# A change to a kernel

A Trainium2 kernel in Tile for eight cores. Each change is traced through the code before it is run; then its result is given, and at the end why.

## The inputs

From the reference program:

~~~python
kernel_name = 'mk_macaron_d1_jaxref_r4_9fc58e'
_drawn_inputs = setup_float32
def setup_float32(seed: int=0):
    np.random.seed(seed)
    _w = jnp.asarray
    def _L0_attn_setup():
        import math
        import jax, jax.numpy as jnp
        import numpy as np
        N_HEAD = 16
        X_INT = -100.0
        Y_INT = 1.0
        POWER = 2
        DIVISOR = 1000.0
        def polymax(x):
            m = Y_INT / X_INT
            lin_cond = (x >= X_INT) & (x <= 0)
            x_lin = jnp.where(lin_cond, x, 0.0)
            lin = jnp.where(lin_cond, m * x_lin + Y_INT, 0.0)
            pos_cond = x > 0
            x_pos = jnp.where(pos_cond, x, 0.0)
            poly = jnp.where(pos_cond, x_pos ** POWER + Y_INT, 0.0)
            return (poly + lin) / DIVISOR
        key = jax.random.key(0)
        k1, k2, k3 = jax.random.split(key, 3)
        B, T, C = (2, 512, 256)
        x = jax.random.normal(k1, (B, T, C), dtype=jnp.float32)
        W_attn = jax.random.normal(k2, (C, 3 * C), dtype=jnp.float32) * (1.0 / math.sqrt(C))
        W_proj = jax.random.normal(k3, (C, C), dtype=jnp.float32) * (1.0 / math.sqrt(C))
        return {'x': x, 'W_attn': W_attn, 'W_proj': W_proj}
    _L0_attn_in = _L0_attn_setup()
    def _L0_ffn_setup():
        import jax, jax.numpy as jnp
        import numpy as np
        key = jax.random.key(0)
        k1, k2, k3, k4, k5 = jax.random.split(key, 5)
        d_in, d_out, r = (256, 256, 32)
        x = jax.random.normal(k1, (8, 2048, d_in), dtype=jnp.float32)
        W = jax.random.normal(k2, (d_out, d_in), dtype=jnp.float32) * (1.0 / np.sqrt(d_in))
        b = jax.random.normal(k3, (d_out,), dtype=jnp.float32) * 0.01
        V_r = jax.random.normal(k4, (d_in, r), dtype=jnp.float32) * (1.0 / np.sqrt(d_in))
        C = jax.random.normal(k5, (d_out, r), dtype=jnp.float32) * (1.0 / np.sqrt(r))
        return {'x': x, 'W': W, 'b': b, 'V_r': V_r, 'C': C}
    _L0_ffn_in = _L0_ffn_setup()
    _d = {'L0_attn_x': _L0_attn_in['x'], 'L0_attn_W_attn': _L0_attn_in['W_attn'], 'L0_attn_W_proj': _L0_attn_in['W_proj'], 'L0_ffn_W': _L0_ffn_in['W'], 'L0_ffn_b': _L0_ffn_in['b'], 'L0_ffn_V_r': _L0_ffn_in['V_r'], 'L0_ffn_C': _L0_ffn_in['C']}
    _x0 = _d['L0_attn_x']
    _d['L0_attn_x'] = jax.random.normal(jax.random.fold_in(jax.random.key(0), 1), (4, 2048, 256), dtype=_x0.dtype)
    del _x0
    return _d
def setup_float32(seed=0):
    import zlib
    import numpy as np
    out = dict(_drawn_inputs(seed))
    spreads = {}
    factors = {'L0_ffn_b': 6.456}
    for name, (base, spread) in spreads.items():
        noise = np.random.default_rng([zlib.crc32(name.encode()), seed]).standard_normal(out[name].shape)
        drawn = base * np.exp(spread * noise) if base else spread * noise
        out[name] = jnp.asarray(drawn.astype(out[name].dtype))
    for name, factor in factors.items():
        out[name] = (out[name] * factor).astype(out[name].dtype)
    return out
def setup_inputs():
    return {k: jnp.asarray(v).astype(jnp.bfloat16) for k, v in setup_float32(0).items()}
~~~

## The kernel

This version passes the check below.

~~~python
import concourse.bass as bass
from concourse import mybir
BF = mybir.dt.bfloat16
F32 = mybir.dt.float32
ALU = mybir.AluOpType
AF = mybir.ActivationFunctionType
ET = mybir.EngineType
P = 128
H = 64
NCH = 8
EPS = 1e-5
GROUPS = [list(range(8))]
QS = 25.0
def input_shard_spec():
    return {"L0_attn_x": (("core_a", "core_b"), None, None)}
def kernel(tc, ins, outs):
    nc = tc.nc
    with tc.sbuf_pool(name="const", bufs=1) as cp:
        bufs = dict(
            ev=[cp.tile([P, 8, 512], BF, name=f"ev{g}") for g in range(4)],
            every=[cp.tile([P, 8, 256], BF, name=f"every{c}") for c in range(NCH)],
        )
        with tc.collective(replica_groups=GROUPS, sems=12,
                           shared_outs=[t[:] for t in bufs["ev"] + bufs["every"]]) as cc:
            body(tc, nc, ins, outs, cp, bufs, cc)
def body(tc, nc, ins, outs, cp, bufs, cc):
    x_in = ins["L0_attn_x"]
    w_attn = ins["L0_attn_W_attn"]
    w_proj = ins["L0_attn_W_proj"]
    w_ffn = ins["L0_ffn_W"]
    b_ffn = ins["L0_ffn_b"]
    v_r = ins["L0_ffn_V_r"]
    c_r = ins["L0_ffn_C"]
    out = outs[0]
    nc.scalar.preload_act_table_set("sqrt_and_others")
    w_sb = cp.tile([P, 2, 256], BF, name="w_sb")
    nc.sync.dma_start(out=w_sb[:], in_=w_ffn[:, :].rearrange("(a p) d -> p a d", p=P))
    vr_sb = cp.tile([P, 2, 32], BF, name="vr_sb")
    nc.sync.dma_start(out=vr_sb[:], in_=v_r[:, :].rearrange("(a p) r -> p a r", p=P))
    pid = nc.sync.partition_id()
    half = pid % 2
    peer = nc.s_assert_within(pid + 1 - 2 * half, 0, 7)
    xv = x_in[:, :, :].rearrange("b (c four p) d -> (b four) p c d", four=4, p=H)
    x_own = cp.tile([P, NCH, 256], BF, name="x_own")
    for g in range(4):
        s = slice(2 * g, 2 * g + 2)
        nc.sync.dma_start(out=x_own[0:H, s, :], in_=xv[bass.ds(half, 1), :, s, :].rearrange("o p c d -> (o p) c d"))
        nc.sync.dma_start(out=x_own[H:P, s, :], in_=xv[bass.ds(3 - half, 1), :, s, :].rearrange("o p c d -> (o p) c d"))
    c_sb = cp.tile([P, 2, 32], BF, name="c_sb")
    nc.scalar.dma_start(out=c_sb[:], in_=c_r[:, :].rearrange("(a p) r -> p a r", p=P))
    b_sb = cp.tile([1, 256], BF, name="b_sb")
    nc.scalar.dma_start(out=b_sb[:], in_=b_ffn[:].rearrange("(o d) -> o d", o=1))
    wkv = cp.tile([P, 2, 512], BF, name="wkv")
    nc.scalar.dma_start(out=wkv[:], in_=w_attn[:, 256:768].rearrange("(a p) d -> p a d", p=P))
    wq_raw = cp.tile([P, 2, 256], BF, name="wq_raw")
    nc.scalar.dma_start(out=wq_raw[:], in_=w_attn[:, 0:256].rearrange("(a p) d -> p a d", p=P))
    ident = cp.tile([P, P], BF, name="ident")
    ones_row = cp.tile([1, P], BF, name="ones_row")
    eps_t = cp.tile([P, 1], F32, name="eps_t")
    gtab = cp.tile([P, 2], F32, name="gtab")
    gate = cp.tile([P, 1], F32, name="gate")
    wp = cp.tile([P, 4, 256], BF, name="wp")
    wq = cp.tile([P, 2, 4, P], BF, name="wq")
    wk = cp.tile([P, 2, 4, P], BF, name="wk")
    aug = cp.tile([P, 4], F32, name="aug")
    aug1 = cp.tile([P, 1], F32, name="aug1")
    bdm = cp.tile([P, 4], F32, name="bdm")
    mlo = cp.tile([P, 1], F32, name="mlo")
    mhi = cp.tile([P, 1], F32, name="mhi")
    glo = cp.tile([P, 1], F32, name="glo")
    ghi = cp.tile([P, 1], F32, name="ghi")
    cmask = cp.tile([P, 2, 4, H], F32, name="cmask")
    nmask = cp.tile([P, 2, 4, H], F32, name="nmask")
    kT = cp.tile([P, 4, 16, P], BF, name="kT")
    qT = cp.tile([P, 4, NCH, P], BF, name="qT")
    kn = cp.tile([P, 4, 16, 32], BF, name="kn")
    vn = cp.tile([P, 16, 256], BF, name="vn")
    x1o = cp.tile([P, NCH, 256], BF, name="x1o")
    sbd = cp.tile([P, NCH, 2, 4, 4, 32], BF, name="sbd")
    U = cp.tile([P, 16, 4, 16], F32, name="U")
    weff = cp.tile([P, 2, 256], BF, name="weff")
    bh = cp.tile([1, 256], BF, name="bh")
    xT1 = [cp.tile([P, 2, 256], BF, name=f"xh2T{g}") for g in range(4)]
    XT = [cp.tile([P, 2, 2, 2, P], BF, name=f"XT{g}") for g in range(4)]
    load = {"act": 0.0, "dve": 0.0, "pool": 0.0}
    with tc.manual_schedule(engines={ET.PE, ET.Activation, ET.DVE, ET.Pool}):
        nc.gpsimd.memset(ident[:].bitcast(F32), 0.0)
        nc.gpsimd.affine_select(out=ident[:], in_=ident[:], pattern=[[-1, P]], compare_op=ALU.not_equal,
                                fill=1.0, base=0, channel_multiplier=1)
        nc.vector.memset(gtab[:, 0:1], 0.0)
        nc.vector.memset(gtab[:, 1:2], 1.0)
        nc.sync.dma_start(out=gate[:], in_=gtab[:, bass.ds(half, 1)])
        nc.vector.memset(eps_t[:], EPS)
        nc.vector.memset(ones_row[:], 1.0)
        nc.vector.memset(mlo[:], 0.0)
        nc.vector.memset(mlo[0:H, :], 1.0)
        nc.vector.memset(wp[:].bitcast(F32), 0.0)
        for hh in range(4):
            nc.sync.dma_start(
                out=wp[32 * hh : 32 * hh + 16, :, :],
                in_=w_proj[:, :].rearrange("(hg hh e) d -> hh e hg d", hg=4, hh=4)[hh],
            )
        nc.vector.memset(wq[:].bitcast(F32), 0.0)
        nc.vector.memset(wk[:].bitcast(F32), 0.0)
        nc.vector.memset(U[:, 0], 0.0)
        def consts_pool():
            nc.gpsimd.memset(aug[:], 0.0)
            nc.gpsimd.affine_select(out=aug[:], in_=aug[:], pattern=[[-32, 4]], compare_op=ALU.not_equal,
                                    fill=1.0, base=-16, channel_multiplier=1)
            nc.gpsimd.memset(bdm[:], -1.0)
            nc.gpsimd.affine_select(out=bdm[:], in_=bdm[:], pattern=[[-32, 4]], compare_op=ALU.is_ge,
                                    fill=0.0, base=0, channel_multiplier=1)
            nc.gpsimd.affine_select(out=bdm[:], in_=bdm[:], pattern=[[32, 4]], compare_op=ALU.is_ge,
                                    fill=0.0, base=31, channel_multiplier=-1)
            for a in range(2):
                nc.gpsimd.tensor_scalar(
                    out=wk[:, a].rearrange("p g (h r) -> p g h r", r=32)[:, :, :, 0:16],
                    in0=wkv[:, a, 0:256].rearrange("p (g h r) -> p g h r", g=4, h=4),
                    scalar1=1.0, scalar2=0.0, op0=ALU.mult, op1=ALU.add)
                nc.gpsimd.tensor_scalar(
                    out=wq[:, a].rearrange("p g (h r) -> p g h r", r=32)[:, :, :, 0:16],
                    in0=wq_raw[:, a].rearrange("p (g h r) -> p g h r", g=4, h=4),
                    scalar1=QS, scalar2=0.0, op0=ALU.mult, op1=ALU.add)
        def consts_pool2():
            nc.gpsimd.memset(kn[:].bitcast(F32)[:, :, :, 8:16], 0.0)
            nc.gpsimd.memset(kn[:, :, :, 16:17], 1.0)
            nc.gpsimd.memset(cmask[:], 1.0)
            nc.gpsimd.affine_select(out=cmask[0:H, 0], in_=cmask[0:H, 0], pattern=[[0, 4], [1, H]], compare_op=ALU.is_ge,
                                    fill=0.0, base=0, channel_multiplier=-1)
            nc.gpsimd.affine_select(out=cmask[:, 1], in_=cmask[:, 1], pattern=[[0, 4], [1, H]], compare_op=ALU.is_ge,
                                    fill=0.0, base=H, channel_multiplier=-1)
            nc.gpsimd.memset(sbd[:].bitcast(F32).rearrange("p c w g h r -> p (c w g h) r")[:, :, 8:16], 0.0)
        def rstd_a(pool, mv, n, tag):
            sd = pool.tile([P, n, 1], F32, name=f"sd_{tag}", tag=f"sd_{tag}")
            nc.scalar.activation(sd[:], mv[:, :, 1:2], AF.Sqrt, bias=eps_t[:])
            return sd
        def rstd_b(pool, mv, sd, n, tag):
            rs = pool.tile([P, n, 1], F32, name=f"rs_{tag}", tag=f"rs_{tag}")
            nc.vector.reciprocal(rs[:], sd[:])
            nm = pool.tile([P, n, 1], F32, name=f"nm_{tag}", tag=f"nm_{tag}")
            nc.vector.scalar_tensor_tensor(out=nm[:], in0=mv[:, :, 0:1], scalar=-1.0, in1=rs[:],
                                           op0=ALU.mult, op1=ALU.mult)
            return rs, nm
        kmap = [0, 1, 2, 3]
        def proj_steps(g, psum):
            steps = []
            def kv_step(u, w):
                b = 4 * g + 2 * u + w
                st = {}
                def pe():
                    st["p"] = ps = psum()
                    for k in range(2):
                        nc.tensor.matmul(ps[:], XT[g][:, k, u, w, :], wkv[:, k, :], start=(k == 0), stop=(k == 1))
                def ev():
                    ps = st["p"]
                    nc.scalar.copy(kn[:, 2 * u + w, :, 0:16], ps[:, 0:256].rearrange("p (h r) -> p h r", h=16))
                    if load["act"] + 0.264 < load["dve"] + 0.331:
                        nc.scalar.copy(vn[:, b, :], ps[:, 256:512])
                        load["act"] += 0.264
                    else:
                        nc.vector.tensor_copy(out=vn[:, b, :], in_=ps[:, 256:512])
                        load["dve"] += 0.331
                    load["act"] += 0.264
                return pe, ev
            def k_step(hg):
                st = {}
                def pe():
                    st["p"] = ps = psum()
                    for k in range(2):
                        nc.tensor.matmul(ps[:], wk[:, k, hg, :], XT[g][:, k].rearrange("p c w i -> p (c w i)"),
                                         start=(k == 0), stop=(k == 1))
                def ev():
                    dst = kT[:, hg, 4 * g : 4 * g + 4, :].rearrange("p b i -> p (b i)")
                    if load["act"] + 0.478 < load["dve"] + 0.598:
                        nc.scalar.copy(dst, st["p"][:])
                        load["act"] += 0.478
                    else:
                        nc.vector.tensor_copy(out=dst, in_=st["p"][:])
                        load["dve"] += 0.598
                return pe, ev
            def q_step(hp):
                st = {}
                def pe():
                    st["p"] = ps = psum()
                    for u in range(2):
                        for k in range(2):
                            nc.tensor.matmul(ps[:, 256 * u : 256 * u + 256], wq[:, k, 2 * hp + u, :], xT1[g][:, k, :],
                                             start=(k == 0), stop=(k == 1), skip_group_check=True)
                def ev():
                    qd = qT[:, 2 * hp : 2 * hp + 2, 2 * g : 2 * g + 2, :].rearrange("p u c i -> p u (c i)")
                    qs = st["p"][:].rearrange("p (u i) -> p u i", u=2)
                    if load["act"] + 0.57 < load["dve"] + 0.6:
                        nc.scalar.activation(qd, qs, AF.Identity, bias=aug1[:])
                        load["act"] += 0.57
                    else:
                        nc.vector.tensor_scalar(out=qd, in0=qs, scalar1=aug1[:], scalar2=None, op0=ALU.add)
                        load["dve"] += 0.6
                return pe, ev
            def state_step(u):
                c = 2 * g + u
                st = {}
                def pe():
                    st["p"] = ps = psum()
                    for w in range(2 if c < NCH - 1 else 1):
                        for hg in range(4):
                            for hh in range(4):
                                h = 4 * hg + hh
                                o = w * 64 + hg * 16
                                nc.tensor.matmul(ps[32 * hh : 32 * hh + 32, o : o + 16], kn[:, 2 * u + w, h, :],
                                                 vn[:, 2 * c + w, 16 * h : 16 * h + 16], start=True, stop=True,
                                                 skip_group_check=True)
                def ev():
                    sp = st["p"][:, 0:128].rearrange("p (w g r) -> p w g r", w=2, g=4)
                    for w in range(2 if c < NCH - 1 else 1):
                        b = 2 * c + w
                        nc.vector.tensor_tensor(out=U[:, b + 1], in0=sp[:, w], in1=U[:, b], op=ALU.add)
                    nc.gpsimd.tensor_tensor(
                        sbd[:, c].rearrange("p w g h r -> p (w g) h r")[:, :, :, 0:16],
                        U[:, 2 * c : 2 * c + 2].rearrange("p w g r -> p (w g) r").unsqueeze(2).to_broadcast([P, 8, 4, 16]),
                        bdm[:].unsqueeze(1).unsqueeze(3).to_broadcast([P, 8, 4, 16]), ALU.mult)
                    load["dve"] += 0.27
                    load["pool"] += 1.0
                return pe, ev
            for u in range(2):
                for w in range(2):
                    steps.append(kv_step(u, w))
            steps += [k_step(hg) for hg in range(4)]
            steps += [q_step(0), q_step(1), state_step(0), state_step(1)]
            return steps
        with tc.sbuf_pool(name="small", bufs=2) as small:
            with tc.sbuf_pool(name="p1", bufs=4) as wp1, tc.psum_pool(name="ps1", bufs=2) as ps1:
                T = [dict() for _ in range(NCH)]
                mv1 = {}
                sd1 = {}
                rn1 = {}
                def weights():
                    nc.scalar.mul(bh[:], b_sb[:], 0.5)
                    rt = ps1.tile([P, 512], BF, name="rt", tag="T")
                    vrT = cp.tile([32, 512], BF, name="vrT")
                    for a in range(2):
                        nc.tensor.transpose(rt[0:32, a * P : a * P + P], vr_sb[:, a, :], ident[:])
                        nc.tensor.transpose(rt[0:32, 256 + a * P : 256 + a * P + P], c_sb[:, a, :], ident[:])
                    nc.scalar.copy(vrT[:], rt[0:32, :])
                    for k in range(2):
                        wps = ps1.tile([P, 256], F32, name="wps", tag="X", bufs=3)
                        for ob in range(2):
                            nc.tensor.matmul(wps[:, ob * P : ob * P + P], w_sb[:, ob, k * P : k * P + P], ident[:],
                                             start=(ob == 0), stop=False, skip_group_check=True)
                        nc.tensor.matmul(wps[:], vrT[:, k * P : k * P + P], vrT[:, 256:512], start=False, stop=True,
                                         skip_group_check=True)
                        nc.scalar.mul(weff[:, k, :], wps[:], 0.5)
                def bn1(t):
                    g = t // 2
                    if t % 2 == 0:
                        mv1[g] = wp1.tile([P, 2, 2], F32, name="mv1")
                    st = wp1.tile([P, 6], F32, name="st")
                    nc.vector.bn_stats(st[:], x_own[:, t, :])
                    nc.vector.bn_aggr(mv1[g][:, t % 2, :], st[:])
                    if t % 2 == 1:
                        sd1[g] = rstd_a(wp1, mv1[g], 2, "a")
                def xh(t):
                    g = t // 2
                    if t % 2 == 0:
                        rn1[g] = rstd_b(wp1, mv1[g], sd1[g], 2, "a")
                    rs, nm = rn1[g]
                    T[t]["xh"] = x = wp1.tile([P, 256], BF, name="xh")
                    nc.gpsimd.tensor_scalar(out=x[:], in0=x_own[:, t, :], scalar1=rs[:, t % 2], scalar2=nm[:, t % 2],
                                            op0=ALU.mult, op1=ALU.add)
                def peA(t):
                    T[t]["X"] = X = ps1.tile([P, 256], F32, name="X", tag="X", bufs=3)
                    nc.tensor.matmul(X[:], ident[:], x_own[:, t, :], start=True, stop=False, skip_group_check=True)
                    nc.tensor.matmul(X[:], ones_row[:], bh[:], start=False, stop=False, skip_group_check=True)
                    Tt = ps1.tile([P, 2, P], BF, name="Tt", tag="T")
                    for k in range(2):
                        nc.tensor.transpose(Tt[:, k, :], T[t]["xh"][:, k * P : k * P + P], ident[:])
                    T[t]["xT"] = xT = wp1.tile([P, 2, P], BF, name="xT")
                    nc.scalar.copy(xT[:], Tt[:])
                def peB(t):
                    X, xT = T[t]["X"], T[t]["xT"]
                    for k in range(2):
                        nc.tensor.matmul(X[:], xT[:, k, :], weff[:, k, :], start=False, stop=(k == 1), skip_group_check=True)
                    nc.scalar.copy(x1o[:, t, :], X[:])
                def bn2(t):
                    st = wp1.tile([P, 6], F32, name="st2")
                    nc.vector.bn_stats(st[:], x1o[:, t, :])
                    T[t]["mv"] = mv = wp1.tile([P, 1, 2], F32, name="mv2")
                    nc.vector.bn_aggr(mv[:, 0, :], st[:])
                    T[t]["sd"] = rstd_a(wp1, mv, 1, "b")
                def xh2(t):
                    rs, nm = rstd_b(wp1, T[t]["mv"], T[t]["sd"], 1, "b")
                    T[t]["xh2"] = x = wp1.tile([P, 256], BF, name="xh2")
                    nc.vector.tensor_scalar(out=x[:], in0=x1o[:, t, :], scalar1=rs[:, 0], scalar2=nm[:, 0],
                                            op0=ALU.mult, op1=ALU.add)
                def peC(t):
                    g = t // 2
                    Tt = ps1.tile([P, 2, P], BF, name="T2", tag="T")
                    for k in range(2):
                        nc.tensor.transpose(Tt[:, k, :], T[t]["xh2"][:, k * P : k * P + P], ident[:])
                    nc.scalar.copy(xT1[g][:, :, (t % 2) * P : (t % 2) * P + P], Tt[:])
                    if t % 2 == 1:
                        send(g)
                def place(g, src, who):
                    for w in range(2):
                        o = H * (w ^ who)
                        nc.sync.dma_start(
                            out=XT[g][:, :, :, w, o : o + H].rearrange("p k c i -> p (k c) i"),
                            in_=src.rearrange("p (kc w i) -> p kc w i", kc=4, w=2)[:, :, w, :])
                def send(g):
                    ev = bufs["ev"][g]
                    inc = cc.remote_dma_broadcast_einops(ev[:], xT1[g][:].rearrange("p k i -> p (k i)"),
                                                         remote_sem=cc.sems[g], repeat="R p f -> S p R f")
                    cc.wait_inc(cc.sems[g], inc, acquire=[ev[:]])
                    place(g, xT1[g][:].rearrange("p k i -> p (k i)"), 0)
                    place(g, ev[:, bass.ds(peer, 1), :].rearrange("p o f -> p (o f)"), 1)
                def ps_proj():
                    return ps1.tile([P, 512], F32, name="pq", tag="Q", bufs=3)
                weights()
                stages = [(0, bn1), (3, xh), (4, peA), (5, peB), (6, bn2), (7, xh2), (8, peC)]
                projq = []
                for k in range(NCH + 9):
                    if k == 1:
                        consts_pool()
                    if k == 3:
                        nc.vector.tensor_reduce(out=aug1[:], in_=aug[:], axis=mybir.AxisListType.X, op=ALU.max)
                        nc.vector.scalar_tensor_tensor(out=bdm[:], in0=aug[:], scalar=1.0001e4, in1=bdm[:],
                                                       op0=ALU.mult, op1=ALU.add)
                        nc.vector.tensor_scalar(out=bdm[:], in0=bdm[:], scalar1=1e4, scalar2=None, op0=ALU.min)
                        nc.vector.tensor_scalar(out=mhi[:], in0=mlo[:], scalar1=-1.0, scalar2=1.0, op0=ALU.mult, op1=ALU.add)
                        nc.vector.scalar_tensor_tensor(out=glo[:], in0=mhi[:], scalar=gate[:], in1=mlo[:],
                                                       op0=ALU.mult, op1=ALU.add)
                        nc.vector.tensor_tensor(out=ghi[:], in0=mlo[:], in1=gate[:], op=ALU.mult)
                        nc.vector.tensor_scalar(out=ghi[:], in0=ghi[:], scalar1=-1.0, scalar2=1.0, op0=ALU.mult, op1=ALU.add)
                    if k == 9:
                        consts_pool2()
                        nc.vector.tensor_scalar(out=cmask[:, 0], in0=cmask[:, 0], scalar1=glo[:], scalar2=None, op0=ALU.mult)
                        nc.vector.tensor_scalar(out=cmask[:, 1], in0=cmask[:, 1], scalar1=ghi[:], scalar2=None, op0=ALU.mult)
                        nc.vector.tensor_scalar(out=nmask[:], in0=cmask[:], scalar1=-1.0, scalar2=None, op0=ALU.mult)
                    for lag, fn in reversed(stages):
                        if 0 <= k - lag < NCH:
                            fn(k - lag)
                for g in range(2):
                    steps = proj_steps(g, ps_proj)
                    prev = None
                    for pe, ev in steps:
                        pe()
                        if prev:
                            prev()
                        prev = ev
                    prev()
            load.update(act=0.0, dve=0.0, pool=0.0)
            with tc.sbuf_pool(name="at", bufs=8) as at, tc.sbuf_pool(name="ep", bufs=2) as ep, \
                    tc.psum_pool(name="psA", bufs=3) as psA, \
                    tc.psum_pool(name="psY", bufs=1) as psY, tc.psum_pool(name="psG", bufs=1) as psG:
                slots = []
                for c in range(NCH):
                    mk = lambda kind, b, t: dict(c=c, kind=kind, b=b, t=t)
                    seq = []
                    F = list(range(4 * c // 2))
                    if not F:
                        seq += [[mk("dd", 0, 0), mk("a", 0, 1)], [mk("a", 0, 0), mk("dd", 0, 1)]]
                    else:
                        seq += [[mk("full", F[0], 0), mk("full", F[0], 1)],
                                [mk("dd", 2 * c, 0), mk("full", F[1], 1)],
                                [mk("a", 2 * c, 0), mk("a", 2 * c, 1)],
                                [mk("full", F[1], 0), mk("dd", 2 * c, 1)]]
                        seq += [[mk("full", b, 0), mk("full", b, 1)] for b in F[2:]]
                    for i, s in enumerate(seq):
                        slots.append(dict(c=c, items=s, first=(i == 0), last=(i == len(seq) - 1)))
                ys = {}
                chains = []
                front = []
                proj = []
                for g in (2, 3):
                    proj += proj_steps(g, lambda: psG.tile([P, 512], F32, name="pg", tag="g"))
                def score_ops(I):
                    c, b, t, kind, sc = I["c"], I["b"], I["t"], I["kind"], I["sc"]
                    ops = []
                    for hg in range(4):
                        for u in range(2):
                            ps = slice(32 * (2 * t + u), 32 * (2 * t + u) + 32)
                            if kind == "full":
                                ops.append((sc[:, u, hg * P : hg * P + P], kT[ps, hg, b, :], qT[ps, hg, c, :]))
                            elif kind == "a":
                                ops.append((sc[:, u, hg * H : hg * H + H], kT[ps, hg, b, :], qT[ps, hg, c, H:P]))
                    if kind == "dd":
                        for hg in range(4):
                            for w in range(2):
                                for u in range(2):
                                    ps = slice(32 * (2 * t + u), 32 * (2 * t + u) + 32)
                                    o = w * 256 + hg * H
                                    ops.append((sc[:, u, o : o + H], kT[ps, hg, b + w, :], qT[ps, hg, c, w * H : w * H + H]))
                    return ops
                def merge(l0, l1, k):
                    res = []
                    i = j = 0
                    while i < len(l0) or j < len(l1):
                        res += l0[i : i + k] + l1[j : j + k]
                        i += k
                        j += k
                    return res
                def do_scores(n):
                    for I in slots[n]["items"]:
                        I["r"] = at.tile([P, 2, 512], BF, name="r")
                        if I["kind"] == "dd":
                            I["lm"] = at.tile([P, 2, 512], BF, name="lm", tag="lm", bufs=2)
                        I["sc"] = psA.tile([P, 2, 512], F32, name="sc")
                    for o, l, r in merge(*[score_ops(I) for I in slots[n]["items"]], 2):
                        nc.tensor.matmul(o, l, r, start=True, stop=True, skip_group_check=True)
                def relu(dst, src, n):
                    a, d = 0.051 + n * 0.000833, 0.065 + n * 0.00104
                    if load["act"] + a <= load["dve"] + d:
                        load["act"] += a
                        nc.scalar.activation(dst, src, AF.Relu)
                    else:
                        load["dve"] += d
                        nc.vector.tensor_scalar(out=dst, in0=src, scalar1=0.0, scalar2=None, op0=ALU.max)
                mb = cmask[:].rearrange("p w g i -> p (w g i)").unsqueeze(1).to_broadcast([P, 2, 512])
                nb = nmask[:].rearrange("p w g i -> p (w g i)").unsqueeze(1).to_broadcast([P, 2, 512])
                def do_evac(n):
                    items = slots[n]["items"]
                    for I in items:
                        if I["kind"] == "dd":
                            load["dve"] += 2.27
                    for I in items:
                        kind, r, sc = I["kind"], I["r"], I["sc"]
                        if kind == "full":
                            relu(r[:], sc[:], 1024)
                        elif kind == "a":
                            relu(r[:, :, 0:256], sc[:, :, 0:256], 512)
                        else:
                            nc.vector.scalar_tensor_tensor(out=r[:], in0=sc[:], scalar=0.0, in1=mb, op0=ALU.max, op1=ALU.mult)
                            nc.vector.scalar_tensor_tensor(out=I["lm"][:], in0=sc[:], scalar=-1e4, in1=nb,
                                                           op0=ALU.add, op1=ALU.mult)
                def do_square(n):
                    for I in slots[n]["items"]:
                        r = I["r"]
                        I["r2"] = r2 = at.tile([P, 2, 512], BF, name="r2")
                        w = 256 if I["kind"] == "a" else 512
                        f = w / 512
                        np_ = 0
                        if load["pool"] + 1.107 * f <= load["dve"] + 0.6 * f:
                            load["pool"] += 1.107 * f
                            np_ = 1
                            nc.gpsimd.tensor_tensor(r2[:, 0, 0:w], r[:, 0, 0:w], r[:, 0, 0:w], ALU.mult)
                        load["dve"] += 0.07 + 0.267 * f * (2 - np_)
                        nc.vector.tensor_tensor(r2[:, np_:2, 0:w], r[:, np_:2, 0:w], r[:, np_:2, 0:w], ALU.mult)
                def av_ops(I):
                    b, t, kind, r, r2 = I["b"], I["t"], I["kind"], I["r"], I["r2"]
                    passes = [r, r2] if kind != "dd" else [r, I["lm"], r2]
                    units = {"full": [(b, 0, 0, P)], "a": [(b, 0, H, P)], "dd": [(b, 0, 0, H), (b + 1, 256, H, P)]}[kind]
                    ops = []
                    for rr in passes:
                        for vb, c0, y0, y1 in units:
                            n = y1 - y0
                            for hg in range(4):
                                for u in range(2):
                                    hh = 2 * t + u
                                    h = 4 * hg + hh
                                    ops.append((hh, hg, y0, y1, vn[:, vb, 16 * h : 16 * h + 16],
                                                rr[:, u, c0 + hg * n : c0 + hg * n + n]))
                    return ops
                def do_av(n):
                    S = slots[n]
                    c = S["c"]
                    if S["first"]:
                        y = psY.tile([P, 4, P], F32, name="y")
                        ys[c] = y
                        for w in range(2):
                            for hg in range(4):
                                nc.tensor.matmul(y[:, hg, w * H : w * H + H],
                                                 sbd[:, c, w, hg].rearrange("p h r -> p (h r)"),
                                                 qT[:, hg, c, w * H : w * H + H],
                                                 start=(hg == 0 and w == 0), stop=False, skip_group_check=True)
                    y = ys[c]
                    for hh, hg, y0, y1, l, r in merge(*[av_ops(I) for I in S["items"]], 2):
                        nc.tensor.matmul(y[32 * hh : 32 * hh + 16, hg, y0:y1], l, r, start=False, stop=False,
                                         skip_group_check=True)
                    if S["last"]:
                        yT = ep.tile([P, 4, P], BF, name="yT")
                        nc.scalar.mul(yT[:], y[:], 1e-7)
                        load["act"] += 0.48
                        chains.append([n + 4, phase3(c, yT)])
                def phase3(c, yT):
                    st = {}
                    def x_pe():
                        X = psG.tile([P, 512], F32, name="X3", tag="g")
                        st["X"] = X
                        nc.tensor.matmul(X[:, 0:256], ident[:], x1o[:, c, :], start=True, stop=False, skip_group_check=True)
                        for hg in range(4):
                            nc.tensor.matmul(X[:, 0:256], yT[:, hg, :], wp[:, hg, :], start=False, stop=(hg == 3),
                                             skip_group_check=True)
                    def x_ev():
                        st["x2"] = x2 = ep.tile([P, 256], F32, name="x2")
                        nc.scalar.copy(x2[:], st["X"][:, 0:256])
                        st3 = ep.tile([P, 6], F32, name="st3")
                        nc.vector.bn_stats(st3[:], st["X"][:, 0:256])
                        st["mv"] = mv3 = ep.tile([P, 1, 2], F32, name="mv3")
                        nc.vector.bn_aggr(mv3[:, 0, :], st3[:])
                        load["act"] += 0.27
                        load["dve"] += 0.45
                    def sq():
                        st["sd"] = rstd_a(ep, st["mv"], 1, "c")
                        load["act"] += 0.19
                    def xh3():
                        rs3, nm3 = rstd_b(ep, st["mv"], st["sd"], 1, "c")
                        st["xh"] = x = ep.tile([P, 256], BF, name="xh3")
                        nc.vector.tensor_scalar(out=x[:], in0=st["x2"][:], scalar1=rs3[:, 0], scalar2=nm3[:, 0],
                                                op0=ALU.mult, op1=ALU.add)
                        load["dve"] += 0.5
                    def t_pe():
                        st["T"] = Tt = psG.tile([P, 2, P], BF, name="T3", tag="g")
                        for k in range(2):
                            nc.tensor.transpose(Tt[:, k, :], st["xh"][:, k * P : k * P + P], ident[:])
                    def t_ev():
                        st["xT"] = xT = ep.tile([P, 2, P], BF, name="xT3")
                        nc.scalar.copy(xT[:], st["T"][:])
                        load["act"] += 0.27
                    def f_pe():
                        st["F"] = F = psG.tile([P, 512], F32, name="F3", tag="g")
                        nc.tensor.matmul(F[:, 0:256], ones_row[:], bh[:], start=True, stop=False, skip_group_check=True)
                        for k in range(2):
                            nc.tensor.matmul(F[:, 0:256], st["xT"][:, k, :], weff[:, k, :], start=False, stop=(k == 1),
                                             skip_group_check=True)
                    def f_ev():
                        st["o"] = o_t = ep.tile([P, 256], BF, name="o_t", bufs=4)
                        nc.vector.tensor_tensor(out=o_t[:], in0=st["F"][:, 0:256], in1=st["x2"][:], op=ALU.add)
                        load["dve"] += 0.33
                    def send():
                        every = bufs["every"][c]
                        sem = cc.sems[4 + c]
                        inc = cc.remote_dma_broadcast_einops(every[:], st["o"][:], remote_sem=sem, repeat="R p f -> S p R f")
                        cc.wait_inc(sem, inc, acquire=[every[:]])
                        ov = out[:, :, :].rearrange("b (c four p) d -> c four p b d", four=4, p=H)
                        ev = every[:].rearrange("p (b two) d -> p b two d", two=2)
                        for w in range(2):
                            for two in range(2):
                                q = two if w == 0 else 3 - two
                                nc.sync.dma_start(out=ov[c, q], in_=ev[H * w : H * w + H, :, two, :])
                    return [("pe", x_pe, x_ev, 2), ("ew", sq, None, 1), ("ew", xh3, None, 2), ("pe", t_pe, t_ev, 3),
                            ("pe", f_pe, f_ev, 2), ("ew", send, None, 0)]
                def slot(n):
                    for fn in front:
                        fn()
                    front.clear()
                    pes = []
                    for ch in chains:
                        if ch[0] > n and n < N + 2:
                            continue
                        kind, fn, ev, gap = ch[1][0]
                        if kind == "pe":
                            if pes:
                                continue
                            pes.append(fn)
                            front.append(ev)
                        else:
                            fn()
                        ch[1].pop(0)
                        ch[0] = n + gap
                    chains[:] = [ch for ch in chains if ch[1]]
                    if not pes and proj:
                        pe, ev = proj.pop(0)
                        pes.append(pe)
                        front.append(ev)
                    if n < N:
                        do_scores(n)
                        do_evac(n)
                    for fn in pes:
                        fn()
                    if 1 <= n <= N:
                        do_square(n - 1)
                    if 2 <= n <= N + 1:
                        do_av(n - 2)
                N = len(slots)
                n = 0
                while n < N + 2 or chains or front:
                    slot(n)
                    n += 1
~~~

## The check

Each version is built for the chip and then run in the instruction-level simulator with its race detector on. The run must end, and the outputs must be finite and agree with the reference within bounds. A version can fail by a data race, a semaphore race, a deadlock, NaN or inf, wrong values, a read of memory that it has not written, or a refusal by the build. The simulator fills memory that was never written with NaN and refuses most reads of bytes that still belong to an earlier tile. Tile gives a tile its slot at its first write; tiles of one tag take their slots in the order in which the code first writes them, while other ready work may be reordered; a deadlock over slots is found when the kernel is built.

## Change 1, to the kernel above

~~~diff
--- before.py
+++ after.py
@@ -32,11 +32,10 @@
     v_r = ins["L0_ffn_V_r"]
     c_r = ins["L0_ffn_C"]
     out = outs[0]
-    nc.scalar.preload_act_table_set("sqrt_and_others")
     w_sb = cp.tile([P, 2, 256], BF, name="w_sb")
-    nc.sync.dma_start(out=w_sb[:], in_=w_ffn[:, :].rearrange("(a p) d -> p a d", p=P))
+    nc.scalar.dma_start(out=w_sb[:], in_=w_ffn[:, :].rearrange("(a p) d -> p a d", p=P))
     vr_sb = cp.tile([P, 2, 32], BF, name="vr_sb")
-    nc.sync.dma_start(out=vr_sb[:], in_=v_r[:, :].rearrange("(a p) r -> p a r", p=P))
+    nc.scalar.dma_start(out=vr_sb[:], in_=v_r[:, :].rearrange("(a p) r -> p a r", p=P))
     pid = nc.sync.partition_id()
     half = pid % 2
     peer = nc.s_assert_within(pid + 1 - 2 * half, 0, 7)
@@ -54,6 +53,7 @@
     nc.scalar.dma_start(out=wkv[:], in_=w_attn[:, 256:768].rearrange("(a p) d -> p a d", p=P))
     wq_raw = cp.tile([P, 2, 256], BF, name="wq_raw")
     nc.scalar.dma_start(out=wq_raw[:], in_=w_attn[:, 0:256].rearrange("(a p) d -> p a d", p=P))
+    nc.scalar.preload_act_table_set("sqrt_and_others")
     ident = cp.tile([P, P], BF, name="ident")
     ones_row = cp.tile([1, P], BF, name="ones_row")
     eps_t = cp.tile([P, 1], F32, name="eps_t")
@@ -153,14 +153,15 @@
                         nc.tensor.matmul(ps[:], XT[g][:, k, u, w, :], wkv[:, k, :], start=(k == 0), stop=(k == 1))
                 def ev():
                     ps = st["p"]
-                    nc.scalar.copy(kn[:, 2 * u + w, :, 0:16], ps[:, 0:256].rearrange("p (h r) -> p h r", h=16))
-                    if load["act"] + 0.264 < load["dve"] + 0.331:
+                    kd, ks = kn[:, 2 * u + w, :, 0:16], ps[:, 0:256].rearrange("p (h r) -> p h r", h=16)
+                    if load["act"] + 0.53 < load["dve"] + 0.66:
+                        nc.scalar.copy(kd, ks)
                         nc.scalar.copy(vn[:, b, :], ps[:, 256:512])
-                        load["act"] += 0.264
+                        load["act"] += 0.53
                     else:
+                        nc.vector.tensor_copy(out=kd, in_=ks)
                         nc.vector.tensor_copy(out=vn[:, b, :], in_=ps[:, 256:512])
-                        load["dve"] += 0.331
-                    load["act"] += 0.264
+                        load["dve"] += 0.66
                 return pe, ev
             def k_step(hg):
                 st = {}
@@ -315,8 +316,7 @@
                 def ps_proj():
                     return ps1.tile([P, 512], F32, name="pq", tag="Q", bufs=3)
                 weights()
-                stages = [(0, bn1), (3, xh), (4, peA), (5, peB), (6, bn2), (7, xh2), (8, peC)]
-                projq = []
+                stages = [(4, peA), (8, peC), (5, peB), (7, xh2), (6, bn2), (0, bn1), (3, xh)]
                 for k in range(NCH + 9):
                     if k == 1:
                         consts_pool()
@@ -325,20 +325,20 @@
                         nc.vector.scalar_tensor_tensor(out=bdm[:], in0=aug[:], scalar=1.0001e4, in1=bdm[:],
                                                        op0=ALU.mult, op1=ALU.add)
                         nc.vector.tensor_scalar(out=bdm[:], in0=bdm[:], scalar1=1e4, scalar2=None, op0=ALU.min)
+                    if k == 9:
+                        consts_pool2()
                         nc.vector.tensor_scalar(out=mhi[:], in0=mlo[:], scalar1=-1.0, scalar2=1.0, op0=ALU.mult, op1=ALU.add)
                         nc.vector.scalar_tensor_tensor(out=glo[:], in0=mhi[:], scalar=gate[:], in1=mlo[:],
                                                        op0=ALU.mult, op1=ALU.add)
                         nc.vector.tensor_tensor(out=ghi[:], in0=mlo[:], in1=gate[:], op=ALU.mult)
                         nc.vector.tensor_scalar(out=ghi[:], in0=ghi[:], scalar1=-1.0, scalar2=1.0, op0=ALU.mult, op1=ALU.add)
-                    if k == 9:
-                        consts_pool2()
                         nc.vector.tensor_scalar(out=cmask[:, 0], in0=cmask[:, 0], scalar1=glo[:], scalar2=None, op0=ALU.mult)
                         nc.vector.tensor_scalar(out=cmask[:, 1], in0=cmask[:, 1], scalar1=ghi[:], scalar2=None, op0=ALU.mult)
                         nc.vector.tensor_scalar(out=nmask[:], in0=cmask[:], scalar1=-1.0, scalar2=None, op0=ALU.mult)
-                    for lag, fn in reversed(stages):
+                    for lag, fn in stages:
                         if 0 <= k - lag < NCH:
                             fn(k - lag)
-                for g in range(2):
+                for g in range(1):
                     steps = proj_steps(g, ps_proj)
                     prev = None
                     for pe, ev in steps:
@@ -348,7 +348,7 @@
                         prev = ev
                     prev()
             load.update(act=0.0, dve=0.0, pool=0.0)
-            with tc.sbuf_pool(name="at", bufs=8) as at, tc.sbuf_pool(name="ep", bufs=2) as ep, \
+            with tc.sbuf_pool(name="at", bufs=8) as at, tc.sbuf_pool(name="ep", bufs=3) as ep, \
                     tc.psum_pool(name="psA", bufs=3) as psA, \
                     tc.psum_pool(name="psY", bufs=1) as psY, tc.psum_pool(name="psG", bufs=1) as psG:
                 slots = []
@@ -370,8 +370,9 @@
                 chains = []
                 front = []
                 proj = []
-                for g in (2, 3):
-                    proj += proj_steps(g, lambda: psG.tile([P, 512], F32, name="pg", tag="g"))
+                for g in (1, 2, 3):
+                    proj += [(a, b, g) for a, b in proj_steps(g, lambda: psG.tile([P, 512], F32, name="pg", tag="g"))]
+                need = {g: min(i for i, S in enumerate(slots) if S["c"] == 2 * g) for g in (1, 2, 3)}
                 def score_ops(I):
                     c, b, t, kind, sc = I["c"], I["b"], I["t"], I["kind"], I["sc"]
                     ops = []
@@ -400,7 +401,7 @@
                     return res
                 def do_scores(n):
                     for I in slots[n]["items"]:
-                        I["r"] = at.tile([P, 2, 512], BF, name="r")
+                        I["r"] = at.tile([P, 2, 512], BF, name="r", bufs=10)
                         if I["kind"] == "dd":
                             I["lm"] = at.tile([P, 2, 512], BF, name="lm", tag="lm", bufs=2)
                         I["sc"] = psA.tile([P, 2, 512], F32, name="sc")
@@ -434,7 +435,7 @@
                 def do_square(n):
                     for I in slots[n]["items"]:
                         r = I["r"]
-                        I["r2"] = r2 = at.tile([P, 2, 512], BF, name="r2")
+                        I["r2"] = r2 = at.tile([P, 2, 512], BF, name="r2", bufs=7)
                         w = 256 if I["kind"] == "a" else 512
                         f = w / 512
                         np_ = 0
@@ -476,10 +477,10 @@
                         nc.tensor.matmul(y[32 * hh : 32 * hh + 16, hg, y0:y1], l, r, start=False, stop=False,
                                          skip_group_check=True)
                     if S["last"]:
-                        yT = ep.tile([P, 4, P], BF, name="yT")
+                        yT = ep.tile([P, 4, P], BF, name="yT", bufs=3)
                         nc.scalar.mul(yT[:], y[:], 1e-7)
                         load["act"] += 0.48
-                        chains.append([n + 4, phase3(c, yT)])
+                        chains.append([max(n + LAG + 2, 8), phase3(c, yT)])
                 def phase3(c, yT):
                     st = {}
                     def x_pe():
@@ -522,7 +523,7 @@
                             nc.tensor.matmul(F[:, 0:256], st["xT"][:, k, :], weff[:, k, :], start=False, stop=(k == 1),
                                              skip_group_check=True)
                     def f_ev():
-                        st["o"] = o_t = ep.tile([P, 256], BF, name="o_t", bufs=4)
+                        st["o"] = o_t = ep.tile([P, 256], BF, name="o_t", bufs=3)
                         nc.vector.tensor_tensor(out=o_t[:], in0=st["F"][:, 0:256], in1=st["x2"][:], op=ALU.add)
                         load["dve"] += 0.33
                     def send():
@@ -543,8 +544,12 @@
                         fn()
                     front.clear()
                     pes = []
-                    for ch in chains:
-                        if ch[0] > n and n < N + 2:
+                    if proj and any(sum(1 for e in proj if e[2] <= g) >= need[g] - n - 1 for g in {e[2] for e in proj}):
+                        pe, ev, _ = proj.pop(0)
+                        pes.append(pe)
+                        front.append(ev)
+                    for ch in chains[:2]:
+                        if ch[0] > n and n < N + LAG:
                             continue
                         kind, fn, ev, gap = ch[1][0]
                         if kind == "pe":
@@ -558,7 +563,7 @@
                         ch[0] = n + gap
                     chains[:] = [ch for ch in chains if ch[1]]
                     if not pes and proj:
-                        pe, ev = proj.pop(0)
+                        pe, ev, _ = proj.pop(0)
                         pes.append(pe)
                         front.append(ev)
                     if n < N:
@@ -568,10 +573,16 @@
                         fn()
                     if 1 <= n <= N:
                         do_square(n - 1)
-                    if 2 <= n <= N + 1:
-                        do_av(n - 2)
+                    if LAG <= n <= N + LAG - 1:
+                        do_av(n - LAG)
+                    if n < 7 and len(pes) == 1 and front and proj:
+                        front.pop(0)()
+                        pe, ev, _ = proj.pop(0)
+                        pe()
+                        front.append(ev)
                 N = len(slots)
+                LAG = 3
                 n = 0
-                while n < N + 2 or chains or front:
+                while n < N + LAG or chains or front:
                     slot(n)
                     n += 1
~~~

### Trace

1. The hunks in order.
- `w_sb`/`vr_sb` loads go to the ACT queue, and the table preload follows the ACT loads.
- kv `ev`: both evacuations of a step (`kn`, `vn`) run on one engine, ACT or DVE.
- `stages` is reordered and iterated forward.
- The `mhi`/`glo`/`ghi` ops move from k=3 to k=9.
- Phase one projects only g=0, and g=1 joins `proj` through psG tag "g" (1 bank).
- Pool counts: ep 2→3, `r` 8→10, `r2` 8→7, `o_t` 4→3, `yT` 3.
- `need`, forced proj pops, `chains[:2]`, an extra pop for n<7, and LAG 2→3.

2. Loads and preload. `weights()` reads `w_sb`, `vr_sb` and `c_sb` after DMAs written under the same names, and Tile adds the waits. The preload still precedes the first ACT op in the code. Closed.

3. kv `ev`. `nc.vector.tensor_copy(out=kd, in_=ks)` reads fp32 PSUM and writes strided bf16 SBUF. That is legal: the Trainium skill lets VectorE read PSUM at any element-aligned address. Columns 16..31 of `kn` come from `consts_pool2` at k=9, before any projection. `kn` is reused across g. Could g=1's kv steps overwrite it under g=0's `state_step`? The state matmuls are traced earlier, so the WAR is tracked. Closed.

4. Stages at iteration k. Each consumer must find its producer's Python object and data.
- peA(k-4) uses `xh` made at k-1, and peC(k-8) uses `xh2` made at k-1.
- peB(k-5) uses the `xT` and X of k-1, and xh2(k-7) uses bn2 of k-1.
- bn2(k-6) uses `x1o` from peB of k-1.
- xh(k-3) for even t needs `sd1[g]`, set at bn1(t+1) in iteration t+1, two iterations earlier.

At k=4, peA(0) finds xh(0) from k=3. At k=16, only peC(7) runs, with xh2(7) from k=14+... corrected: xh2(7) is at 7+7=14 and peC(7) at 15, so k=16 is idle. Tag "X": X[t+1] is first written before peB(t) frees X[t], so two are live against 3 buffers. Tag "T" tiles are copied out at once. Closed.

5. Masks. `mlo` and `gate` are written before k=0. `glo`/`ghi` are written at k=9 just before the `cmask` multiplies, and `consts_pool2` fills `cmask` first. `bdm` keeps its k=3 update, after `consts_pool` at k=1. Closed.

6. g=1 deadlines. Slots per chunk are 2, 4, 6, 8, ..., 16, so N=72, need[1]=6, need[2]=20 and need[3]=42. One g has 12 steps.
- n=0: 12 >= 5 forces step 0. At the end of the slot `front.pop(0)()` evacuates it and step 1's `pe` runs.
- n=5: steps 10 and 11. At n=6 `front` runs step 11's `ev` before `do_scores(6)`.

The k steps (4..7) and q steps (8, 9) are evacuated by then, so `kT` blocks 4..7 and `qT` chunk 2 exist. `sbd` chunk 2 is read at do_av(6), slot 9. Slots 2..5 are chunk 1 and need only g=0. Closed.

7. g=2 and g=3.
- n=6: 12 >= 13 is false, so the idle pop plus the extra pop leave 10.
- n=7 leaves 9; n=8 gives PE to chain 0; n=9 leaves 8; n=10 gives PE to chain 1.
- n=11: 8 >= 8 forces one pop per slot, down to 0 at n=18. The last `ev` runs at n=19, before slot 20.

For g=3 the same inequality takes the last step at n=40 or sooner, with its `ev` at 41. A missing g drops out of the set `{e[2] for e in proj}`. Closed.

8. psG has one slot. Can two tiles need it at once? A pe entry is taken only if `pes` is empty, and the previous `ev` runs from `front` first. The extra pop runs the pending `ev` before the new `pe`. Chains start at slot 8 or later (`max(n + LAG + 2, 8)`), outside n<7. Closed.

9. Chains under the forced stretch.
- Chain 0: `x_pe` at 8, `sq` 10, `xh3` 11, `t_pe` delayed to 19, `f_pe` 22, `send` 24.
- Chain 1: `x_pe` 10, `t_pe` 20, `f_pe` 23, `send` 25.
- Chain 2: `x_pe` only at 25, because of `chains[:2]`.

`yT(0)` is freed at 8, `yT(3)` is written at 22 and `yT(4)` at 32, with chain 1's read at 10. Three buffers suffice. `x2` has two live chains against 3. `o_t(3)` reuses `o_t(0)` after send 0. In the tail each `ev` runs from `front` before the next stage, and the loop ends only when `chains` and `front` are empty. Closed.

10. Slots of `r` and `r2` under LAG 3. At do_evac(n) the live `r` belong to slots n-3..n: 8 of 10. At do_square(n-1) the live `r2` belong to n-3..n-1: 6 of 7. Closed.

11. `lm` keeps 2 buffers. dd slots are 0, 1, 3, 5, 7, 9, 13, 15. The third `lm`, in do_evac(3), needs the first one's slot, whose last reader is do_av(0), now issued later in slot 3. Is that a cycle? DVE stands at the `lm` write.
- PE has scores(3). `sc` tiles 6 and 7 reuse tiles 3 and 4, evacuated in slots 1 and 2.
- PE then has proj step 6. Its psG slot is freed by step 5's `ev`, queued before evac(3).
- PE then has av(0). It needs `r`, `lm` and `r2` of slot 0 (do_square(0) ran in slot 1) and `sbd[0]` from phase one.

None of these needs DVE past the blocked write, so PE reaches av(0) and releases `lm`. Slot 5 reuses slot 1's `lm`, read by av(1) in slot 4; slot 7 reuses slot 3's, read in slot 6. A stall once, with no cycle, since the slot is given at first write and each engine runs its own queue.

12. SBUF bytes per partition, 32 B granularity.
- const: ev+every 65536, loaded weights and `x_own` 8960, `ident`/`ones_row` 512, ten small tiles 320, wp/wq/wk 6144, masks 4096, kT 16384, qT 8192, kn 4096, vn 8192, x1o 4096, sbd 16384, U 4096, weff+bh 1536, xT1 4096, XT 8192, vrT 1024. Total 161856.
- at: 20480 + 14336 + 4096 = 38912.
- ep: 3072 + 3072 + 1536 + 1536 + 1536 + 480 = 11232.

The sum is 212000. The Trainium skill's SBUF page leaves about 208 KiB, 212992 bytes, after the DMA scratch. It fits by under 1,000 bytes, a thin margin. PSUM stays at 8 banks in both phases.

13. Values: the accumulation groups, scale factors and masks are unchanged, and only order and engine move. No fault was found. The riskiest new access is the third `lm` write in do_evac(3), closed by do_av(0)'s independence of later DVE work. Next is the thin SBUF margin. The forecast is a pass.

Verdict before the run: it passes the check (chance of passing: 79 in 100).

### Result

The version passed the check.

## Why change 1 passed

A near version deadlocked:

~~~text
concourse.bass_interp.DeadlockException: Deadlock detected!
Tile x2_2609 (needed by I-2610, InstTensorCopy from kernel.py::495) is waiting for a slot of tag 'x2' (without tag= or offset=, a tile's tag is its name) of pool 'ep' (bufs=2); all of that tag's slots are held by x2_1492, x2_1682.
Tile F3_2637 (needed by I-2638, InstMatmult from kernel.py::521) is waiting for a slot of tag 'g' of pool 'psG' (bufs=1); all of that tag's slots are held by X3_2565.
If the tiles on a line above must be live at the same time, raise bufs= for their tag or give some of them another tag.
[cut]
~~~

From that version to this one:

~~~diff
--- before.py
+++ after.py
@@ -349,5 +349,5 @@
                     prev()
             load.update(act=0.0, dve=0.0, pool=0.0)
-            with tc.sbuf_pool(name="at", bufs=8) as at, tc.sbuf_pool(name="ep", bufs=2) as ep, \
+            with tc.sbuf_pool(name="at", bufs=8) as at, tc.sbuf_pool(name="ep", bufs=3) as ep, \
                     tc.psum_pool(name="psA", bufs=3) as psA, \
                     tc.psum_pool(name="psY", bufs=1) as psY, tc.psum_pool(name="psG", bufs=1) as psG:
@@ -436,5 +436,5 @@
                     for I in slots[n]["items"]:
                         r = I["r"]
-                        I["r2"] = r2 = at.tile([P, 2, 512], BF, name="r2")
+                        I["r2"] = r2 = at.tile([P, 2, 512], BF, name="r2", bufs=7)
                         w = 256 if I["kind"] == "a" else 512
                         f = w / 512
@@ -478,5 +478,5 @@
                                          skip_group_check=True)
                     if S["last"]:
-                        yT = ep.tile([P, 4, P], BF, name="yT")
+                        yT = ep.tile([P, 4, P], BF, name="yT", bufs=3)
                         nc.scalar.mul(yT[:], y[:], 1e-7)
                         load["act"] += 0.48
@@ -524,5 +524,5 @@
                                              skip_group_check=True)
                     def f_ev():
-                        st["o"] = o_t = ep.tile([P, 256], BF, name="o_t", bufs=4)
+                        st["o"] = o_t = ep.tile([P, 256], BF, name="o_t", bufs=3)
                         nc.vector.tensor_tensor(out=o_t[:], in0=st["F"][:, 0:256], in1=st["x2"][:], op=ALU.add)
                         load["dve"] += 0.33
@@ -549,5 +549,5 @@
                         pes.append(pe)
                         front.append(ev)
-                    for ch in chains:
+                    for ch in chains[:2]:
                         if ch[0] > n and n < N + LAG:
                             continue
~~~

The riskiest place is the one-buffer psG tag "g" shared by `X3`, `T3`, `F3` and the projections' `pg`. An `X3` leaves it only when `x_ev` can write an `x2`, and an `x2` is freed only by that chain's `f_ev`, which needs an `F3` from the same tag.

`for ch in chains[:2]:` keeps this acyclic. A third chain cannot run `x_pe` until an older one has left the list at `send`, and `f_ev` is traced before that. So at most two `x2` are live, against three buffers in ep.

The near version walked all `chains` with ep at two. By the loop, chains 0 and 1 run `x_pe` at slots 8 and 10, and the forced projections hold their `f_pe` back to 22 and 23. Chain 2, ready at 16, takes `x_pe` at 21. Its copy needs a third `x2`; the message shows both slots held (x2_1492, x2_1682), and F3_2637 waiting for the slot of X3_2565. `x_ev` waits for `f_ev`, `f_ev` for `F3`, `F3` for `x_ev`. The message shows which tiles hold the slots, and the code shows that their last readers (`f_ev` for `x2`, `x_ev` for `X3`) stand behind the wait. The slot numbers are counted from the code. Either of the two edits alone: not run.

On a chip. No chip run of this version is shown, and a pass in the simulator leaves that open.

The trace in hindsight. The forecast was right. Step 9 decided it: `x_pe` of chain 2 "only at 25, because of `chains[:2]`" recounts correctly, as does "`x2` has two live chains against 3". Step 8's closing of psG depends on that, because an `ev` called first in the code frees its bank only if its own output slot is free. Recounted and holding: 72 slots, `need` of 6, 20 and 42, 8 of 10 `r`, 6 of 7 `r2`, 212000 bytes, under 1,000 spare. No conclusion is false, but the list of dd slots in step 11 is incomplete: it gives the first eight of sixteen. The later ones (21, 23, 31, 33, 43, 45, 57, 59) come at least four slots after the `lm` they reuse, so its "A stall once" holds. The pass settles the thin SBUF margin and the `lm` stall. Step 13 put `lm` first in risk; the near version's message names `x2` and psG instead.

To carry over. When a change delays chain stages behind forced work, count how many chains can be open at once, and check that a tile in a one-buffer PSUM tag can be evacuated without a slot that only a later tile of that tag would free.
